# A change to a kernel

A Trainium2 kernel in raw Bass for eight cores. Each change is traced through the code before it is run; then its result is given, and at the end why.

## The inputs

The reference program's inputs, by name, type and shape, before any split over the cores:

~~~text
L0_attn_x: float32 [8, 4096, 1024]
L0_attn_Wg: float32 [1536, 1024]
L0_attn_Wi: float32 [1536, 1024]
L0_attn_conv_w: float32 [1536, 1, 4]
L0_attn_conv_b: float32 [1536]
L0_attn_lru_Wi: float32 [1536, 1536]
L0_attn_lru_bi: float32 [1536]
L0_attn_lru_Wg: float32 [1536, 1536]
L0_attn_lru_bg: float32 [1536]
L0_attn_lam: float32 [1536]
L0_attn_Wo: float32 [1024, 1536]
L0_ffn_W_r: float32 [1024, 1024]
L0_ffn_W_k: float32 [1024, 1024]
L0_ffn_W_v: float32 [1024, 1024]
L0_ffn_mu_r: float32 [1024]
L0_ffn_mu_k: float32 [1024]
~~~

## The kernel

This version passes the check below. Parts that the changes do not touch are left out, as marked.

~~~python
import numpy as np
import concourse.bass as bass
import concourse.mybir as mybir
from contextlib import ExitStack
from concourse.bass_utils import run_bass_kernel_spmd
F32 = mybir.dt.float32
BF16 = mybir.dt.bfloat16
F16 = mybir.dt.float16
AF = mybir.ActivationFunctionType
ALU = mybir.AluOpType
D, H = 1024, 1536
ND, NH = 8, 12
N_CORES = 8
T, HT, BT = 1024, 512, 128
NB = T // BT
XP = T + 16
UP = T + 4
RING = 7
LAG = 3
AHEAD = 2
N_U, N_XT, N_XTN, N_XA, N_TMP, N_AL, N_TT, N_TG = 2, 3, 2, 5, 2, 3, 3, 1
BATCHES = ((0, 2), (2, 4), (4, 6), (6, 8), (8, 10), (10, 11), (11, 12))
GEOM = {
    "wi": (NH, D), "wr": (ND, D), "wg": (NH, D),
    "lwi": (NH, H), "lwg": (NH, H),
# ... lines 26 to 32 stand in the diff
        if s < ND:
            step.append(("v", s))
        if s + AHEAD < ND:
# ... lines 36 to 60 stand in the diff
        o += [("wi", j, 2 * j), ("wg", j, 2 * j + 1)]
# ... lines 62 to 69 stand in the diff
WPOS = {(nm, j): i for i, (nm, j, _) in enumerate(WORDER)}
NKEPT = 2 * NH + ND + 2 * NH
KEPT = ("wi", "wg", "wk", "lwi", "lwg")
# ... lines 73 to 78 stand in the diff
    out_d = nc.dram_tensor("out", [D, S], F32, kind="ExternalOutput")
    cvec_d = nc.dram_tensor("cvec", [128, 112], F32, kind="ExternalInput")
    w_in = {nm: nc.dram_tensor(nm, [nb * 128, K], F32, kind="ExternalInput")
            for nm, (nb, K) in GEOM.items()}
    w_scr = {nm: nc.dram_tensor(nm + "_s", [GEOM[nm][0] * 128, GEOM[nm][1]], BF16,
                                kind="Internal") for nm in KEPT}
    stack = ExitStack()
    def sb(name, shape, dt):
        return stack.enter_context(nc.sbuf_tensor(name, shape, dt))
    xn = [sb(f"xn{i}", [128, ND * XP], BF16) for i in range(2)]
    xs = sb("xs", [128, ND * T], BF16)
    ka = sb("ka", [128, ND * T], BF16)
    y = sb("y", [128, NH * T], BF16)
    gg = sb("gg", [128, NH * T], BF16)
    u = sb("u", [128, N_U * UP], BF16)
    hist = sb("hist", [128, NH * 4], BF16)
    ring = sb("ring", [128, RING * H], BF16)
    xt = sb("xt_sb", [128, N_XT * D], F32)
    xtn = sb("xtn", [128, N_XTN * D], BF16)
    xa = sb("xa", [128, N_XA * T], F32)
    tmp = sb("tmp", [128, N_TMP * T], F32)
    al = sb("al", [128, N_AL * T], F32)
    sh = sb("sh", [128, T], F32)
    tt = sb("tt", [128, N_TT * T], F16)
    tg = sb("tg", [128, N_TG * T], F16)
    cv = sb("cv", [128, 112], F32)
    ident = sb("ident", [128, 128], BF16)
    sc = sb("sc", [128, 4 * NH + 2 * ND], F32)
    s_half, bi_h, bg_h, hc = (sc[:, k * NH:(k + 1) * NH] for k in range(4))
    omu = sc[:, 4 * NH:]
    cb = sb("cb", [128, 2], F32)
    bst = sb("bst", [128, 2 * 12], F32)
    mv = sb("mv", [128, NB * 2], F32)
# ... lines 112 to 126 stand in the diff
    p = sem("p")
    p_t = sem("p_t")
    g_id = sem("g_id")
    g_xtn = sem("g_xtn")
    v_ms = sem("v_ms")
    v_bs = sem("v_bs")
# ... lines 133 to 139 stand in the diff
    v_xk = sem("v_xk")
    v_halo = sem("v_halo")
    v_ig = sem("v_ig")
    v_xb = sem("v_xb")
    v_scan = sem("v_scan")
    v_hc = sem("v_hc")
    v_gh = sem("v_gh")
    v_e = sem("v_e")
    v_xe = sem("v_xe")
    v_o = sem("v_o")
    a_c = sem("a_c")
    a_sd = sem("a_sd")
    a_xtn = sem("a_xtn")
    a_ev = sem("a_ev")
    a_hr = sem("a_hr")
    a_u = sem("a_u")
    a_w3 = sem("a_w3")
    a_hs = sem("a_hs")
    a_re = sem("a_re")
    a_ka = sem("a_ka")
    a_gg = sem("a_gg")
    a_sr = sem("a_sr")
    a_sk = sem("a_sk")
    a_ti = sem("a_ti")
    a_tg = sem("a_tg")
    a_al = sem("a_al")
    a_sq = sem("a_sq")
    a_be = sem("a_be")
    a_tr = sem("a_tr")
    def half(buf, j, h):
        return buf[:, j * T + h * HT: j * T + (h + 1) * HT]
    def tile(buf, j):
        return buf[:, j * T:(j + 1) * T]
    def slot(buf, i, n):
        return buf[:, (i % n) * T:(i % n + 1) * T]
    def xnv(c, j, lo, n):
        b = j * XP + 16 + lo
        return xn[c % 2][:, b:b + n]
    def xn_tiles(c, lo, hi, col, n):
        return xn[c % 2].rearrange("p (j n) -> p j n", j=ND)[:, lo:hi, col:col + n]
    def uv(j, lo, n):
        b = (j % N_U) * UP + lo
        return u[:, b:b + n]
    def tokens(c, b):
        if c == 0 and b >= N_XT:
            return xa[:, (b - N_XT) * D:(b - N_XT + 1) * D]
        s = b if c == 0 else (NB * (c - 1) + b) % N_XT
        return xt[:, s * D:(s + 1) * D]
    def normal(b):
        return xtn[:, (b % N_XTN) * D:(b % N_XTN + 1) * D]
    def wslot(c, m):
        return (NW * c + m) % RING
    def wview(c, nm, j):
        s = wslot(c, WPOS[nm, j])
        return ring[:, s * H: s * H + GEOM[nm][1]]
    def landed(n, slots):
        return 16 * (n // slots + 1)
    def tokens_landed(e, c, b):
        if c == 0:
            e.wait_ge(d_f[b], 16)
# ... lines 200 to 242 stand in the diff
            if n < 0:
                c, n = c - 1, n + NP
            if c < 0:
                return
            if n < P_K:
                e.wait_ge(a_gg if n % 2 else a_w3, 12 * c + n // 2 + 1)
            elif n < P_L:
                e.wait_ge(a_re, 8 * c + n - P_K + 1)
# ... lines 251 to 258 stand in the diff
                e.wait_ge(d_w[wslot(c, m)], landed(NW * c + m, RING))
                banks_free(c, n)
            w = wview(c, nm, j)
            nk = GEOM[nm][1] // 128
            for k in range(nk):
                if j == 0 and h == 0 and ready is not None:
                    ready(k)
                mm = e.matmul(psum[n % 4][:, h * HT:(h + 1) * HT],
                              w[:, k * 128:(k + 1) * 128], moving(k, h),
                              start=(k == 0), stop=(k == nk - 1))
# ... lines 269 to 301 stand in the diff
                          lambda k: e.wait_ge(v_xk, 8 * c + k + 1))
            for j in range(NH):
                for h in range(2):
                    group(c, P_L + 2 * j, "lwi", j, h, lambda k, h: half(y, k, h),
                          lambda k: e.wait_ge(v_y, 12 * c + k + 1))
# ... lines 307 to 316 stand in the diff
                        elif kind == "v":
                            group(c, n, "wv", j, h, lambda k, h: half(ka, k, h),
                                  lambda k: e.wait_ge(a_ka, 8 * c + k + 1))
                        else:
                            group(c, n, "wo", j, h, lambda k, h: half(gg, k, h),
                                  lambda k: e.wait_ge(v_gh, 12 * c + k + 1))
    def vector_program(e):
        def stats(c, b):
            i = NB * c + b
            st = bst[:, 12 * (i % 2):12 * (i % 2) + 12]
            tokens_landed(e, c, b)
            if i >= 2:
                e.wait_ge(v_mv, i - 1)
            for k in range(2):
                e.bn_stats(st[:, 6 * k:6 * k + 6], tokens(c, b)[:, k * 512:(k + 1) * 512]
                           ).then_inc(v_bs, 1)
            if c > 0:
                e.wait_ge(a_sd, ln_set(c - 1, b))
                e.wait_ge(v_ln, ln_set(c - 1, b))
            e.wait_ge(v_bs, 2 * i + 2)
            e.bn_aggr(mv[:, 2 * b:2 * b + 2], st).then_inc(v_mv, 1)
        def scales(c, lo, hi):
            e.wait_ge(v_mv, NB * c + hi)
            e.wait_ge(a_sd, ln_set(c, lo))
            if c > 0:
                for b in range(lo, hi):
                    normalized(e, c - 1, b)
            e.reciprocal(rstd[:, lo:hi], sd[:, lo:hi]).then_inc(v_rs, 1)
            e.wait_ge(v_rs, ln_set(c, lo))
            e.scalar_tensor_tensor(nmr[:, lo:hi], mv[:, 2 * lo:2 * hi:2], -1.0,
                                   rstd[:, lo:hi], ALU.mult, ALU.mult
                                   ).then_inc(v_ln, 1)
        def shift_k(c, j):
            e.wait_ge(a_sk, 8 * c + j + 1)
            e.scalar_tensor_tensor(tile(xs, j), xnv(c, j, 0, T), cv[:, 104 + j:105 + j],
                                   sh[:, :], ALU.mult, ALU.add).then_inc(v_xk, 1)
        def shift_r(c, j):
            e.wait_ge(a_sr, 8 * c + j + 1)
            e.scalar_tensor_tensor(tile(xs, j), xnv(c, j, 0, T), cv[:, 96 + j:97 + j],
                                   sh[:, :], ALU.mult, ALU.add).then_inc(v_xr, 1)
        def conv(c, j):
            i = 12 * c + j
            t = slot(tmp, j, N_TMP)
            e.wait_ge(a_w3, i + 1)
            for tap in (2, 1):
                if tap == 1:
                    e.wait_ge(v_cc, 2 * i + 1)
                e.scalar_tensor_tensor(t, uv(j, tap, T),
                                       cv[:, 4 * j + tap:4 * j + tap + 1], t,
                                       ALU.mult, ALU.add).then_inc(v_cc, 1)
            e.wait_ge(v_cc, 2 * i + 2)
            e.scalar_tensor_tensor(tile(y, j), uv(j, 0, T), cv[:, 4 * j:4 * j + 1], t,
                                   ALU.mult, ALU.add).then_inc(v_y, 1)
        def recur(c, j):
            i = 12 * c + j
            b = slot(tmp, j, N_TMP)
            e.wait_ge(a_be, i + 1)
            e.scalar_tensor_tensor(b, slot(tt, 20 * c + j, N_TT), 1.0, b,
                                   ALU.add, ALU.mult).then_inc(v_ig, 1)
            e.wait_ge(v_ig, i + 1)
            e.tensor_mul(b, b, tile(y, j)).then_inc(v_xb, 1)
            e.wait_ge(v_xb, i + 1)
            if c > 0:
                e.wait_ge(v_hc, 12 * (c - 1) + j + 1)
            e.tensor_tensor_scan(b, slot(al, j, N_AL), b, hc[:, j:j + 1],
                                 ALU.mult, ALU.add).then_inc(v_scan, 1)
            e.wait_ge(v_scan, i + 1)
            e.tensor_copy(hc[:, j:j + 1], b[:, T - 1:T]).then_inc(v_hc, 1)
            e.wait_ge(a_gg, i + 1)
# ... lines 386 to 392 stand in the diff
            else:
                e.wait_ge(v_gh, 12 * c + 12)
            e.wait_ge(a_tr, r + 1)
            e.wait_ge(p, NG * c + pair_done(n))
            e.scalar_tensor_tensor(t, slot(tt, 20 * c + 12 + j, N_TT), 1.0,
                                   psum[n % 4][:, :], ALU.add, ALU.mult
                                   ).then_inc(v_e, 1)
            e.wait_ge(v_e, r + 1)
            e.wait_ge(d_xa[r % N_XA], landed(r, N_XA))
            a = slot(xa, r, N_XA)
# ... lines 403 to 416 stand in the diff
        e.memset(cb[:, 0:1], 0.25 * 1.000001).then_inc(v_ms, 1)
        e.memset(cb[:, 1:2], 1e-5).then_inc(v_ms, 1)
        e.memset(hc, 0.0).then_inc(v_ms, 1)
# ... lines 420 to 432 stand in the diff
                conv(c, j)
                if j < ND:
                    shift_k(c, j)
            if not last:
                e.tensor_copy(xn_tiles(c + 1, 0, ND, 15, 1),
# ... lines 438 to 446 stand in the diff
                recur(c, j)
                if j + 2 < ND:
# ... lines 449 to 483 stand in the diff
                e.wait_ge(v_rs, ln_set(c - 1, hi - 1))
            e.activation(sd[:, lo:hi], mv[:, 2 * lo + 1:2 * hi:2], AF.Sqrt,
                         bias=cb[:, 1:2]).then_inc(a_sd, 1)
        def shift_k(c, j):
            if j >= 1:
                e.wait_ge(v_xk, 8 * c + j)
            elif c > 0:
                e.wait_ge(v_xr, 8 * c)
                e.wait_ge(v_halo, c)
            for h in range(2):
                xn_landed(e, c, h)
            e.activation(sh[:, :], xnv(c, j, -1, T), AF.Copy,
                         scale=omu[:, ND + j:ND + j + 1]).then_inc(a_sk, 1)
        def shift_r(c, j):
            if j >= 1:
                e.wait_ge(v_xr, 8 * c + j)
            else:
                e.wait_ge(v_xk, 8 * c + 8)
            e.activation(sh[:, :], xnv(c, j, -1, T), AF.Copy,
                         scale=omu[:, j:j + 1]).then_inc(a_sr, 1)
        def evict_u(c, j):
            i = 12 * c + j
            n = 2 * j
            if j >= N_U:
                e.wait_ge(v_y, i - N_U + 1)
            elif c > 0:
                e.wait_ge(v_y, 12 * c)
            if c > 0:
                e.wait_ge(a_hs, 12 * (c - 1) + j + 1)
            e.activation(uv(j, 0, 3), hist[:, 4 * j:4 * j + 3], AF.Copy
                         ).then_inc(a_hr, 1)
            e.wait_ge(p, NG * c + pair_done(n))
            e.activation(uv(j, 3, T), psum[n % 4][:, :], AF.Copy).then_inc(a_u, 1)
            if j >= N_TMP:
                e.wait_ge(v_y, i - N_TMP + 1)
            elif c > 0:
                e.wait_ge(v_xe, 8 * c)
            e.activation(slot(tmp, j, N_TMP), psum[n % 4][:, :], AF.Identity,
                         bias=cv[:, 48 + j:49 + j], scale=cv[:, 4 * j + 3:4 * j + 4]
# ... lines 523 to 525 left out
            e.activation(hist[:, 4 * j:4 * j + 3], uv(j, T, 3), AF.Copy
                         ).then_inc(a_hs, 1)
        def gelu(c, j):
            n = 2 * j + 1
            e.wait_ge(p, NG * c + pair_done(n))
            e.activation(tile(gg, j), psum[n % 4][:, :], AF.Gelu).then_inc(a_gg, 1)
        def square_k(c, j):
            i = 8 * c + j
            n = P_K + j
            t = slot(al, i % 2, N_AL)
            e.wait_ge(p, NG * c + pair_done(n))
            if j >= 2:
                e.wait_ge(a_ka, i - 1)
            elif c > 0:
                e.wait_ge(v_scan, 12 * c)
            e.activation(t, psum[n % 4][:, :], AF.Relu).then_inc(a_re, 1)
            e.wait_ge(a_re, i + 1)
            e.activation(tile(ka, j), t, AF.Square, scale=0.7071067811865476
                         ).then_inc(a_ka, 1)
        def tt_free(n):
# ... lines 546 to 551 left out
            else:
                e.wait_ge(v_e, 8 * c + k - 12 + 1)
        def gates(c, j):
            i = 12 * c + j
            n = P_L + 2 * j
            tt_free(20 * c + j)
            e.wait_ge(p, NG * c + pair_done(n))
            e.activation(slot(tt, 20 * c + j, N_TT), psum[n % 4][:, :], AF.Tanh,
                         bias=bi_h[:, j:j + 1], scale=0.5).then_inc(a_ti, 1)
            if i >= N_TG:
                e.wait_ge(a_al, i - N_TG + 1)
            e.wait_ge(p, NG * c + pair_done(n + 1))
            e.activation(slot(tg, i, N_TG), psum[(n + 1) % 4][:, :], AF.Tanh,
                         bias=bg_h[:, j:j + 1], scale=0.5).then_inc(a_tg, 1)
            if i >= N_AL:
                e.wait_ge(v_scan, i - N_AL + 1)
                e.wait_ge(a_sq, i - N_AL + 1)
            if j < N_AL:
                e.wait_ge(a_ka, 8 * c + 8)
            e.wait_ge(a_tg, i + 1)
            sh_j = s_half[:, j:j + 1]
            e.activation(slot(al, j, N_AL), slot(tg, i, N_TG), AF.Exp, bias=sh_j,
                         scale=sh_j).then_inc(a_al, 1)
        def root(c, j):
            i = 12 * c + j
            b = slot(tmp, j, N_TMP)
            e.wait_ge(a_al, i + 1)
            if j >= N_TMP:
                e.wait_ge(v_gh, i - N_TMP + 1)
                e.wait_ge(v_hc, i - N_TMP + 1)
            else:
                e.wait_ge(v_y, 12 * c + 12)
            e.activation(b, slot(al, j, N_AL), AF.Square).then_inc(a_sq, 1)
            e.wait_ge(a_sq, i + 1)
# ... lines 586 to 616 stand in the diff
                evict_u(c, j)
# ... lines 618 to 635 stand in the diff
                    if j < ND:
# ... lines 637 to 663 stand in the diff
                            ALU.mult, ALU.add).then_inc(g_xtn, 1)
        for c in range(NCH):
# ... lines 666 to 677 stand in the diff
                    src = w_in[nm]
                else:
                    src = w_scr[nm]
                    if c == 1:
# ... lines 682 to 687 stand in the diff
            if n >= N_XT:
                normalized(e, *divmod(NB + n - N_XT, NB))
            else:
                normalized(e, 0, n)
# ... lines 692 to 701 stand in the diff
                e.wait_ge(d_o[r % N_XA], landed(r - N_XA, N_XA))
            e.dma_start(slot(xa, r, N_XA),
                        x_d.ap()[j * 128:(j + 1) * 128, c * T:(c + 1) * T]
                        ).then_inc(d_xa[r % N_XA], 16)
        def store_out(c, j):
            r = 8 * c + j
            a = slot(xa, r, N_XA)
            o = out_d.ap()[j * 128:(j + 1) * 128, c * T:(c + 1) * T]
            e.wait_ge(v_o, r + 1)
            if r + 1 < 8 * NCH:
                e.dma_start(o, a).then_inc(d_o[r % N_XA], 16)
                return
            e.dma_start(o[:, :HT], a[:, :HT]).then_inc(d_o[r % N_XA], 16)
            e.wait_ge(v_o, r + 2)
            e.dma_start(o[:, HT:], a[:, HT:]).then_inc(d_o[r % N_XA], 16)
        def store_weights(lo, hi):
            for m in range(lo, hi):
                nm, j, _ = WORDER[m]
                e.wait_ge(d_w[m % RING], landed(m, RING))
                e.dma_start(w_scr[nm].ap()[j * 128:(j + 1) * 128, :],
                            wview(0, nm, j)).then_inc(d_s[m % RING], 16)
        e.dma_start(cv[:], cvec_d.ap()[:, :]).then_inc(d_cv, 16)
        for b in range(NB):
            e.dma_start(tokens(0, b), xt_d.ap()[b * BT:(b + 1) * BT, :]
                        ).then_inc(d_f[b], 16)
        for c in range(NCH):
            last = c + 1 == NCH
            if c == 0:
                store_weights(0, NH)
            if not last:
                for b in range(N_XT):
# ... lines 733 to 756 stand in the diff
                    if j + N_XA < ND:
                        load_residual(c, j + N_XA)
        for s in range(N_XA):
            n = len(range(s, 8 * NCH, N_XA)) + ((8 * NCH - 1) % N_XA == s)
            e.wait_ge(d_o[s], 16 * n)
    with nc.Block() as blk:
        blk.tensor(tensor_program)
        blk.scalar(scalar_program)
        blk.vector(vector_program)
        blk.gpsimd(gpsimd_program)
        blk.sync(sync_program)
    return nc
def _blk(W, nb, K):
    a = np.asarray(W, dtype=np.float32).reshape(nb, 128, K // 128, 128)
    a = a.transpose(0, 3, 2, 1)
    return np.ascontiguousarray(a.reshape(nb * 128, K))
def make_inputs(x_b, Wg, Wi, conv_w, conv_b, lru_Wi, lru_bi, lru_Wg, lru_bg,
                lam, Wo, W_r, W_k, W_v, mu_r, mu_k):
    cv = np.zeros((128, 112), np.float32)
    cv[:, 0:48] = np.asarray(conv_w, np.float32).reshape(NH, 128, 4) \
        .transpose(1, 0, 2).reshape(128, 48)
    cv[:, 48:60] = np.asarray(conv_b, np.float32).reshape(NH, 128).T
    cv[:, 60:72] = np.asarray(lam, np.float32).reshape(NH, 128).T
    cv[:, 72:84] = np.asarray(lru_bi, np.float32).reshape(NH, 128).T
    cv[:, 84:96] = np.asarray(lru_bg, np.float32).reshape(NH, 128).T
    cv[:, 96:104] = np.asarray(mu_r, np.float32).reshape(ND, 128).T
    cv[:, 104:112] = np.asarray(mu_k, np.float32).reshape(ND, 128).T
    shared = {
        "cvec": cv,
        "wg": _blk(Wg, NH, D),
        "wi": _blk(Wi, NH, D),
        "lwi": _blk(lru_Wi, NH, H),
        "lwg": _blk(lru_Wg, NH, H),
        "wo": _blk(Wo, ND, H),
        "wr": _blk(W_r, ND, D),
        "wk": _blk(W_k, ND, D),
        "wv": _blk(W_v, ND, D),
# ... lines 794 to 798 left out
def kernel(L0_attn_x, L0_attn_Wg, L0_attn_Wi, L0_attn_conv_w, L0_attn_conv_b,
# ... lines 800 to 806 left out
    for b in range(B):
        in_maps.append(make_inputs(
# ... lines 809 to 813 left out
    out = np.stack([np.ascontiguousarray(np.asarray(r["out"]).T)
                    for r in res.results], axis=0)
    return out.astype(np.float32)
~~~

## The check

Each version is built for the chip and then run in the instruction-level simulator with its race detector on. The run must end, and the outputs must be finite and agree with the reference within bounds. A version can fail by a data race, a semaphore race, a deadlock, NaN or inf, wrong values, a read of memory that it has not written, or a refusal by the build. The simulator fills memory that was never written with NaN and refuses most reads of bytes that still belong to an earlier tile. The race detector takes semaphore waits and drains, with what follows from them, as order. Queue order serves between TensorE's matmuls and transposes, except in the row-tile case below; on another engine it does not order a compute instruction's write after an earlier compute instruction's read, whatever the distance. It also counts as data races, when nothing orders them, two engines on one PSUM bank and 32-partition quadrant, reads included; two matmuls from different row tiles of one tiling mode into one bank and quadrant; and two Pool instructions in which different Q7 cores both read or both write the same 16 partitions, the cores being counted from each operand's start partition. A wait on an engine's compute instruction covers its earlier compute instructions. Most reads of SBUF or PSUM bytes last written under another tensor's name are refused, padding included.

## Change 1, to the kernel above

~~~diff
--- before.py
+++ after.py
@@ -26,7 +26,7 @@
     "wk": (ND, D), "wv": (ND, D), "wo": (ND, H),
 }
 P_K, P_L, P_TAIL = 24, 32, 56
-def tail_steps():
+def tail_steps(last):
     steps = [[("r", j) for j in range(AHEAD)]]
     for s in range(ND + LAG):
         step = []
@@ -36,25 +36,27 @@
             step.append(("r", s + AHEAD))
         if s >= LAG:
             step.append(("o", s - LAG))
+        if not last and 1 <= s < 1 + NB:
+            step.append(("t", s - 1))
         steps.append(step)
     return steps
-TAIL = tail_steps()
-LN_SETS = ((0, 3), (3, 4), (4, 7), (7, 8))
-P_T = {}
-for _step in TAIL:
-    for _t in _step:
-        P_T[_t] = P_TAIL + len(P_T)
-T_P = {n: t for t, n in P_T.items()}
-NP = P_TAIL + len(P_T)
+TAILS = {last: tail_steps(last) for last in (False, True)}
+LN_FIRST = ((0, 1), (1, 3), (3, 5), (5, 7), (7, 8))
+LN_SETS = ((0, 3), (3, 4), (4, 5), (5, 6), (6, 7), (7, 8))
+A_ORDER = [(k, j, h) for h in range(2) for j in range(2) for k in "ug"]
+A_ORDER += [(k, j, h) for j in range(2, NH) for h in range(2) for k in "ug"]
+P_TS = {}
+for _last, _steps in TAILS.items():
+    _all = [t for _step in _steps for t in _step]
+    P_TS[_last] = {t: P_TAIL + i for i, t in enumerate(_all)}
+NP = P_TAIL + len(P_TS[False])
 NG = 2 * NP
-def first_done(n):
+def half_done(n, h):
     if n < P_K:
-        return 4 * (n // 2) + n % 2 + 1
-    return 2 * n + 1
+        return A_ORDER.index(("ug"[n % 2], n // 2, h)) + 1
+    return 2 * n + h + 1
 def pair_done(n):
-    if n < P_K:
-        return 4 * (n // 2) + n % 2 + 3
-    return 2 * n + 2
+    return half_done(n, 1)
 def weight_order():
     o = []
     for j in range(NH):
@@ -62,8 +64,8 @@
     o += [("wk", j, P_K + j) for j in range(ND)]
     for j in range(NH):
         o += [("lwi", j, P_L + 2 * j), ("lwg", j, P_L + 2 * j + 1)]
-    for step in TAIL:
-        o += [("w" + kind, j, P_T[kind, j]) for kind, j in step]
+    for step in TAILS[True]:
+        o += [("w" + kind, j, (kind, j)) for kind, j in step]
     return o
 WORDER = weight_order()
 NW = len(WORDER)
@@ -73,6 +75,8 @@
 def build_program(S):
     NCH = S // T
     assert S % T == 0
+    def p_t_of(c, kind, j):
+        return P_TS[c + 1 == NCH][kind, j]
     nc = bass.Bass("TRN2", target_bir_lowering=False)
     x_d = nc.dram_tensor("x", [D, S], F32, kind="ExternalInput")
     xt_d = nc.dram_tensor("xt", [S, D], F32, kind="ExternalInput")
@@ -112,15 +116,14 @@
     sd = sb("sd", [128, NB], F32)
     rstd = sb("rstd", [128, NB], F32)
     nmr = sb("nmr", [128, NB], F32)
-    psum = [stack.enter_context(nc.psum_tensor(f"pb{i}", [128, T], F32))
-            for i in range(4)]
+    pb = stack.enter_context(nc.psum_tensor("pb", [128, 4 * T], F32))
+    psum = [pb[:, i * T:(i + 1) * T] for i in range(4)]
     def sem(name):
         return stack.enter_context(nc.semaphore("sem_" + name))
     d_cv = sem("d_cv")
     d_f = [sem(f"d_f{b}") for b in range(NB)]
     d_w = [sem(f"d_w{s}") for s in range(RING)]
     d_xt = [sem(f"d_xt{s}") for s in range(N_XT)]
-    d_tp = [sem(f"d_tp{s}") for s in range(N_XTN)]
     d_xa = [sem(f"d_xa{s}") for s in range(N_XA)]
     d_o = [sem(f"d_o{s}") for s in range(N_XA)]
     d_s = [sem(f"d_s{s}") for s in range(RING)]
@@ -133,7 +136,6 @@
     v_mv = sem("v_mv")
     v_rs = sem("v_rs")
     v_ln = sem("v_ln")
-    v_ev = sem("v_ev")
     v_cc = sem("v_cc")
     v_y = sem("v_y")
     v_xr = sem("v_xr")
@@ -200,43 +202,23 @@
         else:
             n = NB * (c - 1) + b
             e.wait_ge(d_xt[n % N_XT], landed(n, N_XT))
-    def on_gpsimd(b):
-        return b in (1, 3, 5)
     def normalized(e, c, b):
-        i = NB * c + b
-        if c == 0 and on_gpsimd(b):
-            e.wait_ge(g_xtn, (b + 1) // 2)
-        elif c == 0:
-            e.wait_ge(a_xtn, len([t for t in range(b + 1) if not on_gpsimd(t)]))
+        if c == 0:
+            e.wait_ge(g_xtn, b + 1)
         else:
-            e.wait_ge(a_xtn, i + 1 - 3)
-    def on_vector(b):
-        return b in (2, 5)
-    EV = {}
-    for b in range(NB):
-        EV[b] = 1 + len([t for t in EV if on_vector(t) == on_vector(b)])
-    def first_evicted(e, b):
-        e.wait_ge(v_ev if on_vector(b) else a_ev, EV[b])
-    def evict_first(e, b):
-        e.wait_ge(p_t, b + 1)
-        src = psum[2 + b % 2].rearrange("p (j n) -> p j n", j=ND)
-        dst = xn_tiles(0, 0, ND, 16 + b * BT, BT)
-        if on_vector(b):
-            e.tensor_copy(dst, src).then_inc(v_ev, 1)
-        else:
-            e.activation(dst, src, AF.Copy).then_inc(a_ev, 1)
+            e.wait_ge(a_xtn, NB * (c - 1) + b + 1)
+    def first_banks(b):
+        banks = pb.rearrange("p (b j n) -> p b j n", b=8, j=4)
+        if b < 4:
+            lo = 4 + 2 * (b % 2)
+            return banks[:, lo:lo + 2]
+        return banks[:, 1:4:2]
     def ln_set(c, b):
-        if c == 0:
-            return b + 1
-        return NB + 4 * (c - 1) + [lo <= b < hi for lo, hi in LN_SETS].index(True) + 1
+        sets = LN_SETS if c else LN_FIRST
+        n = [lo <= b < hi for lo, hi in sets].index(True) + 1
+        return n if c == 0 else len(LN_FIRST) + len(LN_SETS) * (c - 1) + n
     def xn_landed(e, c, h):
-        if c == 0:
-            for b in ((2, 3), (5, 7))[h]:
-                first_evicted(e, b)
-            return
-        for b in (4 * h + 2, 4 * h + 3):
-            n = NB * (c - 1) + b
-            e.wait_ge(d_tp[n % N_XTN], landed(n, N_XTN))
+        e.wait_ge(a_ev, 8 * c + 4 * h + 4)
     def tensor_program(e):
         def banks_free(c, n):
             n -= 4
@@ -251,8 +233,11 @@
             elif n < P_TAIL:
                 e.wait_ge(a_tg if n % 2 else a_ti, 12 * c + (n - P_L) // 2 + 1)
             else:
-                kind, j = T_P[n]
-                e.wait_ge({"r": a_tr, "v": v_e, "o": v_o}[kind], 8 * c + j + 1)
+                kind, j = [t for t, m in P_TS[c + 1 == NCH].items() if m == n][0]
+                if kind == "t":
+                    e.wait_ge(a_ev, 8 * (c + 1) + j + 1)
+                else:
+                    e.wait_ge({"r": a_tr, "v": v_e, "o": v_o}[kind], 8 * c + j + 1)
         def group(c, n, nm, j, h, moving, ready):
             if h == 0:
                 m = WPOS[nm, j]
@@ -269,33 +254,42 @@
             mm.then_inc(p, 1)
         def transpose_first(b):
             normalized(e, 0, b)
-            if b >= 2:
-                first_evicted(e, b - 2)
+            if b >= 5:
+                e.wait_ge(a_ev, b)
+            elif b >= 2:
+                e.wait_ge(a_ev, b - 1)
             for j in range(ND):
-                mm = e.matmul(psum[2 + b % 2][:, j * BT:(j + 1) * BT],
+                mm = e.matmul(first_banks(b)[:, j // 4, j % 4, :],
                               normal(b)[:, j * 128:(j + 1) * 128], ident[:, :],
                               start=True, stop=True)
             mm.then_inc(p_t, 1)
+        def transpose(c, n, b):
+            normalized(e, c + 1, b)
+            banks_free(c, n)
+            for j in range(ND):
+                mm = e.matmul(psum[n % 4][:, j * 128:(j + 1) * 128],
+                              normal(b)[:, j * 128:(j + 1) * 128], ident[:, :],
+                              start=True, stop=True)
+                if j % 4 == 3:
+                    mm.then_inc(p, 1)
         e.wait_ge(g_id, 2)
         for b in range(4):
             transpose_first(b)
         for c in range(NCH):
-            for j in range(NH):
-                for h in range(2):
-                    if j == 0:
-                        xn_landed(e, c, h)
-                    group(c, 2 * j, "wi", j, h,
-                          lambda k, h: xnv(c, k, h * HT, HT), None)
-                    if c == 0 and j == 0 and h == 0:
+            for kind, j, h in A_ORDER:
+                if j == 0 and kind == "u":
+                    xn_landed(e, c, h)
+                if c == 0 and h == 0 and j < 2:
+                    first = 2 * j + (kind == "g")
+                    if first == 1:
                         transpose_first(4)
+                    elif first == 2:
                         transpose_first(5)
-                    group(c, 2 * j + 1, "wg", j, h,
-                          lambda k, h: xnv(c, k, h * HT, HT), None)
-                    if c == 0 and j == 0 and h == 0:
                         transpose_first(6)
+                    elif first == 3:
                         transpose_first(7)
-                        first_evicted(e, 5)
-                        first_evicted(e, 7)
+                group(c, 2 * j + (kind == "g"), "wi" if kind == "u" else "wg", j, h,
+                      lambda k, h: xnv(c, k, h * HT, HT), None)
             for j in range(ND):
                 for h in range(2):
                     group(c, P_K + j, "wk", j, h, lambda k, h: half(xs, k, h),
@@ -307,10 +301,13 @@
                 for h in range(2):
                     group(c, P_L + 2 * j + 1, "lwg", j, h,
                           lambda k, h: half(y, k, h), None)
-            for step in TAIL:
+            for step in TAILS[c + 1 == NCH]:
                 for kind, j in step:
+                    n = p_t_of(c, kind, j)
+                    if kind == "t":
+                        transpose(c, n, j)
+                        continue
                     for h in range(2):
-                        n = P_T[kind, j]
                         if kind == "r":
                             group(c, n, "wr", j, h, lambda k, h: half(xs, k, h),
                                   lambda k: e.wait_ge(v_xr, 8 * c + k + 1))
@@ -386,7 +383,7 @@
             e.tensor_mul(tile(gg, j), tile(gg, j), b).then_inc(v_gh, 1)
         def gated(c, j):
             r = 8 * c + j
-            n = P_T["v", j]
+            n = p_t_of(c, "v", j)
             t = slot(tmp, j, N_TMP)
             if j >= N_TMP:
                 e.wait_ge(v_xe, r - N_TMP + 1)
@@ -403,14 +400,14 @@
             e.tensor_add(a, a, t).then_inc(v_xe, 1)
         def output(c, j):
             r = 8 * c + j
-            n = P_T["o", j]
+            n = p_t_of(c, "o", j)
             a = slot(xa, r, N_XA)
             e.wait_ge(v_xe, r + 1)
             if r + 1 < 8 * NCH:
                 e.wait_ge(p, NG * c + pair_done(n))
                 e.tensor_add(a, a, psum[n % 4][:, :]).then_inc(v_o, 1)
                 return
-            e.wait_ge(p, NG * c + first_done(n))
+            e.wait_ge(p, NG * c + half_done(n, 0))
             e.tensor_add(a[:, :HT], a[:, :HT], psum[n % 4][:, :HT]).then_inc(v_o, 1)
             e.wait_ge(p, NG * c + pair_done(n))
             e.tensor_add(a[:, HT:], a[:, HT:], psum[n % 4][:, HT:]).then_inc(v_o, 1)
@@ -420,13 +417,13 @@
         e.memset(hist[:], 0.0).then_inc(v_ms, 1)
         e.memset(xn_tiles(0, 0, ND, 15, 1), 0.0).then_inc(v_ms, 1)
         e.wait_ge(v_ms, 5)
-        stats(0, 0)
+        due = []
         for b in range(NB):
-            if b + 1 < NB:
-                stats(0, b + 1)
-            scales(0, b, b + 1)
-            if b >= 1 and on_vector(b - 1):
-                evict_first(e, b - 1)
+            stats(0, b)
+            if due:
+                scales(0, *due.pop())
+            due += [t for t in LN_FIRST if t[1] == b + 1]
+        scales(0, *due.pop())
         for c in range(NCH):
             last = c + 1 == NCH
             for j in range(NH):
@@ -438,9 +435,6 @@
                               xn_tiles(c, 0, ND, 15 + T, 1)).then_inc(v_halo, 1)
                 for b in range(3):
                     stats(c + 1, b)
-                scales(c + 1, 0, 3)
-                stats(c + 1, 3)
-                scales(c + 1, 3, 4)
             shift_r(c, 0)
             shift_r(c, 1)
             for j in range(NH):
@@ -449,35 +443,44 @@
                     shift_r(c, j + 2)
                 if last:
                     continue
-                if j == 4:
-                    stats(c + 1, 4)
-                elif j == 5:
-                    stats(c + 1, 5)
-                    stats(c + 1, 6)
-                elif j == 7:
-                    scales(c + 1, 4, 7)
-                elif j == 10:
-                    stats(c + 1, 7)
-            for s, step in enumerate(TAIL):
+                if j == 9:
+                    scales(c + 1, 0, 3)
+            for s, step in enumerate(TAILS[last]):
                 for kind, j in step:
                     if kind == "v":
                         gated(c, j)
+                        if not last and 4 <= s <= NB:
+                            scales(c + 1, s - 1, s)
                     elif kind == "o":
                         output(c, j)
-                if not last and s == 1:
-                    scales(c + 1, 7, 8)
+                if not last and 3 <= s < NB:
+                    stats(c + 1, s)
     def scalar_program(e):
         def normalize(c, b):
-            i = NB * c + b
             e.wait_ge(v_ln, ln_set(c, b))
-            if i >= NB + N_XTN:
-                n = i - NB - N_XTN
-                e.wait_ge(d_tp[n % N_XTN], landed(n, N_XTN))
-            elif i >= N_XTN:
-                e.wait_ge(p_t, i - N_XTN + 1)
+            if b >= N_XTN:
+                e.wait_ge(p, NG * (c - 1) + pair_done(p_t_of(c - 1, "t", b - N_XTN)))
+            else:
+                e.wait_ge(p_t, NB)
             e.activation(normal(b), tokens(c, b), AF.Identity,
                          bias=nmr[:, b:b + 1], scale=rstd[:, b:b + 1]
                          ).then_inc(a_xtn, 1)
+        def evict_first(b):
+            e.wait_ge(p_t, b + 1)
+            dst = xn[0].rearrange("p (b j n) -> p b j n", b=2, j=4)
+            dst = dst[:, :, :, 16 + b * BT:16 + (b + 1) * BT]
+            if b < 4:
+                e.activation(dst, first_banks(b), AF.Copy).then_inc(a_ev, 1)
+                return
+            for k in range(2):
+                op = e.activation(dst[:, k], first_banks(b)[:, k], AF.Copy)
+            op.then_inc(a_ev, 1)
+        def evict_block(c, b):
+            n = p_t_of(c - 1, "t", b)
+            e.wait_ge(p, NG * (c - 1) + pair_done(n))
+            e.activation(xn_tiles(c, 0, ND, 16 + b * BT, BT),
+                         psum[n % 4].rearrange("p (j n) -> p j n", j=ND), AF.Copy
+                         ).then_inc(a_ev, 1)
         def deviation(c, lo, hi):
             e.wait_ge(v_mv, NB * c + hi)
             if c > 0:
@@ -586,31 +589,25 @@
             e.activation(b, b, AF.Sqrt, bias=cb[:, 0:1], scale=-0.25
                          ).then_inc(a_be, 1)
         def tanh_r(c, j):
-            n = P_T["r", j]
+            n = p_t_of(c, "r", j)
             tt_free(20 * c + 12 + j)
             e.wait_ge(p, NG * c + pair_done(n))
             e.activation(slot(tt, 20 * c + 12 + j, N_TT), psum[n % 4][:, :], AF.Tanh,
                          scale=0.5).then_inc(a_tr, 1)
         e.wait_ge(d_cv, 16)
         e.wait_ge(v_ms, 5)
-        e.activation(s_half, cv[:, 60:72], AF.Exp).then_inc(a_c, 1)
-        e.wait_ge(a_c, 1)
-        e.activation(s_half, s_half, AF.Ln, bias=1.0).then_inc(a_c, 1)
-        e.wait_ge(a_c, 2)
-        e.activation(s_half, s_half, AF.Copy, scale=-4.0).then_inc(a_c, 1)
+        e.activation(sd[:, 0:1], cb[:, 1:2], AF.Sqrt).then_inc(a_c, 1)
         e.activation(bi_h, cv[:, 72:84], AF.Copy, scale=0.5).then_inc(a_c, 1)
         e.activation(bg_h, cv[:, 84:96], AF.Copy, scale=0.5).then_inc(a_c, 1)
-        e.activation(omu, cv[:, 96:112], AF.Copy, scale=-1.0, bias=1.0
-                     ).then_inc(a_c, 1)
-        e.wait_ge(a_c, 6)
-        deviation(0, 0, 1)
-        for b in range(NB + 1):
-            if b + 1 < NB:
-                deviation(0, b + 1, b + 2)
-            if b < NB and not on_gpsimd(b):
-                normalize(0, b)
-            if b > 0 and not on_vector(b - 1):
-                evict_first(e, b - 1)
+        e.activation(omu, cv[:, 96:112], AF.Copy, scale=-1.0, bias=1.0).then_inc(a_c, 1)
+        e.wait_ge(a_c, 4)
+        for lo, hi in LN_FIRST:
+            deviation(0, lo, hi)
+            for b in range(lo - 2, hi - 2):
+                if b >= 0:
+                    evict_first(b)
+        evict_first(NB - 2)
+        evict_first(NB - 1)
         for c in range(NCH):
             last = c + 1 == NCH
             for j in range(NH):
@@ -618,18 +615,15 @@
                 gelu(c, j)
                 if j < ND:
                     shift_k(c, j)
+            if c == 0:
+                e.activation(s_half, cv[:, 60:72], AF.Exp).then_inc(a_c, 1)
+                e.wait_ge(a_c, 5)
+                e.activation(s_half, s_half, AF.Ln, bias=1.0).then_inc(a_c, 1)
+                e.wait_ge(a_c, 6)
+                e.activation(s_half, s_half, AF.Copy, scale=-4.0).then_inc(a_c, 1)
+                e.wait_ge(a_c, 7)
             for j in range(ND):
                 square_k(c, j)
-                if last:
-                    continue
-                if j == 2:
-                    deviation(c + 1, 0, 3)
-                elif 3 <= j < 6:
-                    normalize(c + 1, j - 3)
-                elif j == 6:
-                    deviation(c + 1, 3, 4)
-                elif j == 7:
-                    normalize(c + 1, 3)
             for lo, hi in BATCHES:
                 for j in range(lo, hi):
                     gates(c, j)
@@ -637,27 +631,27 @@
                         shift_r(c, j)
                 for j in range(lo, hi):
                     root(c, j)
-                if last:
-                    continue
-                if hi == 8:
-                    deviation(c + 1, 4, 7)
-                elif hi == 10:
-                    normalize(c + 1, 4)
-                elif hi == 12:
-                    deviation(c + 1, 7, 8)
-            for s, step in enumerate(TAIL):
+                if hi == 10 and not last:
+                    deviation(c + 1, 0, 3)
+            for s, step in enumerate(TAILS[last]):
                 for kind, j in step:
                     if kind == "r":
                         tanh_r(c, j)
-                if not last and 2 <= s < 5:
-                    normalize(c + 1, s + 3)
+                if last:
+                    continue
+                if 4 <= s <= NB:
+                    deviation(c + 1, s - 1, s)
+                if 1 <= s <= NB:
+                    normalize(c + 1, s - 1)
+                if 2 <= s <= NB + 1:
+                    evict_block(c + 1, s - 2)
     def gpsimd_program(e):
         e.memset(ident[:], 1.0).then_inc(g_id, 1)
         e.wait_ge(g_id, 1)
         e.affine_select(ident[:], ident[:], [[-1, 128]], ALU.is_equal, 0.0, base=0,
                         channel_multiplier=1).then_inc(g_id, 1)
         def normalize_first(b):
-            e.wait_ge(v_ln, b + 1)
+            e.wait_ge(v_ln, ln_set(0, b))
             if b >= N_XTN:
                 e.wait_ge(p_t, b - N_XTN + 1)
             e.tensor_scalar(normal(b), tokens(0, b), rstd[:, b:b + 1], nmr[:, b:b + 1],
@@ -666,12 +660,14 @@
             for m, (nm, j, _) in enumerate(WORDER):
                 i = NW * c + m
                 s = wslot(c, m)
-                if c == 0 and m < 3:
-                    normalize_first((1, 3, 5)[m])
-                    e.wait_ge(d_f[(2, 4, 7)[m]], 16)
+                if c == 0 and m < 5:
+                    e.wait_ge(d_f[(0, 2, 4, 6, 7)[m]], 16)
                 if i >= RING:
                     cb_, mb = divmod(i - RING, NW)
-                    e.wait_ge(p, NG * cb_ + pair_done(WORDER[mb][2]))
+                    n = WORDER[mb][2]
+                    if mb >= NKEPT:
+                        n = p_t_of(cb_, *n)
+                    e.wait_ge(p, NG * cb_ + pair_done(n))
                     if cb_ == 0 and mb < NKEPT:
                         e.wait_ge(d_s[s], landed(mb, RING))
                 if c == 0 or m >= NKEPT:
@@ -682,6 +678,10 @@
                         e.wait_ge(d_s[m % RING], landed(m, RING))
                 e.dma_start(wview(c, nm, j), src.ap()[j * 128:(j + 1) * 128, :]
                             ).then_inc(d_w[s], 16)
+                if c == 0 and m < RING:
+                    normalize_first(m)
+                    if m + 1 == RING:
+                        normalize_first(NB - 1)
     def sync_program(e):
         def load_tokens(c, b):
             n = NB * (c - 1) + b
@@ -692,10 +692,6 @@
             t0 = c * T + b * BT
             e.dma_start(tokens(c, b), xt_d.ap()[t0:t0 + BT, :]
                         ).then_inc(d_xt[n % N_XT], 16)
-        def transpose_block(c, b):
-            normalized(e, c, b)
-            e.dma_start_transpose(xn_tiles(c, 0, ND, 16 + b * BT, BT), normal(b)
-                                  ).then_inc(d_tp[b % N_XTN], 16)
         def load_residual(c, j):
             r = 8 * c + j
             if r >= N_XA:
@@ -733,24 +729,14 @@
                     load_tokens(c + 1, b)
             if c == 0:
                 store_weights(NH, 2 * NH + ND)
-            if not last:
-                for b in range(NB // 2):
-                    transpose_block(c + 1, b)
-                    load_tokens(c + 1, b + N_XT)
-                    if c == 0:
-                        store_weights(2 * NH + ND + 2 * b, 2 * NH + ND + 2 * b + 2)
             if c == 0:
-                store_weights(2 * NH + ND + NB, NKEPT)
-                normalized(e, 0, 5)
-                normalized(e, 0, 7)
+                store_weights(2 * NH + ND, NKEPT)
+                normalized(e, 0, NB - 1)
             for i in range(N_XA):
                 load_residual(c, i)
-            for s, step in enumerate(TAIL):
-                if not last and s == 0:
-                    transpose_block(c + 1, 4)
-                    load_tokens(c + 1, NB - 1)
-                elif not last and 2 <= s < 5:
-                    transpose_block(c + 1, s + 3)
+            for s, step in enumerate(TAILS[last]):
+                if not last and 1 <= s <= NB - N_XT:
+                    load_tokens(c + 1, s - 1 + N_XT)
                 if s > LAG:
                     j = s - LAG - 1
                     store_out(c, j)
~~~

### Trace

1. Hunks in order.
- `tail_steps(last)` adds ("t", s-1) transposes. `TAILS`, `P_TS`, `LN_FIRST`, a new `LN_SETS`, `A_ORDER` and `half_done` replace the old tables.
- Tail entries of `WORDER` carry (kind, j).
- PSUM becomes one tensor `pb` with four slices. `d_tp` and `v_ev` go.
- `normalized`, `ln_set` and `xn_landed` are rewritten; `first_banks` is added.
- Tensor: new `transpose`, interleaved phase A. Vector: set-wise `scales`, no eviction.
- Scalar: `evict_first`, `evict_block`, `s_half` moved. GpSimd normalizes all of chunk 0. Sync loses its DMA transposes.

2. Numbering of `p`. Phase A has 48 groups, n=0..23, in `A_ORDER`: u0h0, g0h0, u1h0, g1h0, u0h1, g0h1, u1h1, g1h1, then u2h0, g2h0, u2h1, g2h1. So `pair_done(0)`=5, `pair_done(3)`=8, and `pair_done(4)`=11. Each transpose increments at `j % 4 == 3`, twice, which matches 2n+2. A non-last tail has 32 entries, so NP=88 and NG=176. The last chunk has 24, but nothing follows it, so `NG * c` holds. 88 is a multiple of 4, so banks continue across chunks.

3. Tail map: r0 56, r1 57, v0 58, r2 59, v1 60, r3 61, t0 62, v2 63, r4 64, t1 65, v3 66, r5 67, o0 68, t2 69, v4 70, r6 71, o1 72, t3 73, v5 74, r7 75, o2 76, t4 77, v6 78, o3 79, t5 80, v7 81, o4 82, t6 83, o5 84, t7 85, o6 86, o7 87. The enumerated step is one above the builder's s, so t(s-2) is in step s. That matches `evict_block(c + 1, s - 2)` for s=2..9.

4. Do the chunk-0 banks clash? `first_banks` gives 2 KiB banks 4,5 or 6,7 for b<4 and banks 1,3 afterwards. Transposes 2 and 3 wait `a_ev` 1 and 2, the evictions of 0 and 1. Transpose 4 takes fresh banks. 5, 6 and 7 wait `a_ev` 5, 6 and 7, the block before each. u0h0 and g0h0 write banks 0 and 2; u1h0 and g1h0 write 4 and 6, freed by `xn_landed` (`a_ev`>=4). u0h1 and g0h1 write 1 and 3 only after `a_ev`>=8. The skill page on PSUM says reads colliding in one bank and quadrant count too; no pair here shares a bank unordered. For b>=4 there are two activations with one increment on the second, and a wait on it covers the first.

5. Does start-up circle? Vector: stats 0, 1, scales(0,1), stats 2, 3, scales(1,3), stats 4, 5, scales(3,5), stats 6, 7, scales(5,7), scales(7,8). Scalar: deviations (0,1) and (1,3), evict 0, deviation (3,5), evict 1, 2, deviation (5,7), evict 3, 4, deviation (7,8), evict 5, 6, 7. Evict 0 needs set 1 only. Evict 2 needs set 2. Evict 3 needs set 3, whose deviation came earlier. Evict 4 needs transpose 4, which follows u0h0, which needs `a_ev`>=4 and weight 0. GpSimd normalizes block m after weight m for m up to 6, and block 7 right after block 6, before weight 7; block 6 waits `p_t`>=5, reached with weight 0 loaded, and block 7 waits `p_t`>=6, reached with weight 1. No cycle.

6. Is the early `sd[:, 0:1]` Sqrt unordered with `deviation(0, 0, 1)`? `a_c`>=4 stands between them: four increments, Sqrt included. `cb` is covered by `v_ms`. `s_half` then takes 5, 6, 7 with `e.wait_ge(a_c, 7)` before the gates; its columns are apart from `bi_h` and `hc`.

7. Set counts. `v_rs`, `v_ln` and `a_sd` rise once per set: 5 in chunk 0, then 6 per chunk. `ln_set(1,0)`=6, `ln_set(1,3)`=7, `ln_set(1,7)`=11, `ln_set(2,0)`=12. `deviation(1,3,4)` waits `v_rs` at `ln_set(0,3)`=3, the reciprocal that read sd column 3. `scales` waits for the old normalization of each block before overwriting rstd and nmr. `stats` waits `a_sd` and `v_ln` of the old set before rewriting mv.

8. Can the tail deadlock? Scalar step s does tanh_r, deviation(s-1), normalize(s-1), evict(s-2).
- Before it: deviation(0,3) follows root 9; vector's scales follow recur 9.
- s=2: t0 (62) needs normalize 0 and gated(0) for bank slice 2; both are earlier.
- s=4: r5 needs bank of v2, gated at s=3. Deviation(3) needs stats(3), vector s=3, whose tokens sync loads at s=1 after `a_xtn` for block 0. Scales(3) follows gated(3), whose v3 needs evict 0. Normalize(3) needs t1. Evict 2 needs t2, behind o0, whose bank needs tanh 4. Nothing points forward.
- s=5: o1 waits output(0), behind scales(3), already fed by deviation(3).
- s=6: gated(5) needs residual 5, loaded by sync at s=4 after `store_out` 0; sync's preceding token load 6 waits normalize(3), scalar s=4.
- s=8: stats(7) is at vector s=7, its tokens loaded at sync s=5 after normalize(4). v7 (81) needs evict 4, t6 needs output(3).
- s=9: o5 needs evict 5, t7 needs gated(7). o7 needs evict 6. The next chunk's g0 waits `a_ev` for t7.

9. `xtn` reuse: `normalize` with b<2 waits only `e.wait_ge(p_t, NB)`. For chunk 2, block 0, the last reader of slot 0 is t6 in chunk 0. Scalar's own `evict_block(1, 6)` waited on that p value earlier, so the write is ordered after the read. For chunk 1 `p_t`>=8 covers it.

10. `xn` reuse: `evict_block(c+1, b)` writes the buffer of chunk c-1. Its p wait comes from the tail of chunk c, where r groups waited all `v_xr` of c, later on Vector than the shift_r of c-1; phase A matmuls of c-1 are earlier on TensorE. The halo at column 15 is outside columns 16 on.

11. Tokens: `load_tokens` for n>=3 waits normalized(divmod(n+5, 8)). n=3 gives (1,0), n=8 gives (1,5), consistent with `a_xtn` counting from chunk 1. n<3 waits `g_xtn`. Residuals into xa wait `g_xtn`>=8.

12. Weights: four ring slots are held at once in early phase A, out of 7. `WORDER` tail follows `TAILS[True]`, the same w order as the longer tail; `p_t_of(cb_, *n)` unpacks only when mb>=NKEPT=56. The sync stores to m=55 need landings that depend on no later sync work.

13. Operand legality: each matmul output is 128 fp32 columns within one bank. The evictions are ScalarE reads of PSUM, allowed, with bf16 outputs in SBUF. The b<4 pattern has three free dimensions at most. `pb` is 16 KiB per partition, which the Trainium skill's PSUM page gives as the whole of it. No printed line uses a removed name.

14. No fault is found. The riskiest new access is transposes 4 to 7 into banks 1 and 3 during phase A, closed by `a_ev`>=b and by `xn_landed` before u0h1; next is the xtn write of blocks 0 and 1, closed by `evict_block`'s wait. The forecast is that it passes, with the remaining doubt on tail ordering.

Verdict before the run: it passes the check (chance of passing: 88 in 100).

### Result

The version passed the check. It also gave the right result on a Trainium2 chip.

## Why change 1 passed

A near version deadlocked:

~~~text
DeadlockException: Deadlock detected!
simulate(): machine quiescent with 5 timeline(s) still parked — deadlock:
  Core 0: PL waits for DVE, DVE waits for ACT, ACT waits for PE, PE waits for PL.
  Core 0: PL is stuck at I-10691 (EventSemaphore, just before kernel.py:647): sem_v_ln (Sem146) is 4 and must be >= 5. DVE I-9147 (TensorScalarPtr, kernel.py:331) would add 1, but comes 3 instructions after I-9144, where DVE is stuck; 9 more instructions would add to it.
[cut]
~~~

From that version to this one (the hunks that bear on the fault; 21 others are left out):

~~~diff
--- before.py
+++ after.py
@@ -642,5 +652,5 @@
                         channel_multiplier=1).then_inc(g_id, 1)
         def normalize_first(b):
-            e.wait_ge(v_ln, b + 1)
+            e.wait_ge(v_ln, ln_set(0, b))
             if b >= N_XTN:
                 e.wait_ge(p_t, b - N_XTN + 1)
~~~

The easiest place to break was the start-up, where `LN_FIRST` groups eight blocks into five sets, so `v_ln` rises only 5 times in chunk 0. Each wait on it must count sets, as `e.wait_ge(v_ln, ln_set(0, b))` now does: block 4 lies in (3, 5), so it waits for 3.

The near version kept `e.wait_ge(v_ln, b + 1)`, right in the kernel before the change because chunk 0 then had one set per block. With sets, block 4 demands 5, the set (7, 8). That is the message's PL wait: `sem_v_ln` is 4 and must be >= 5.

The missing add, I-9147, is likely the last instruction of `scales(0, 7, 8)`. I-9144, three earlier, then fits its wait on `a_sd`. The rest is likely this: ScalarE issues `deviation(0, 7, 8)` only after `evict_first(4)`, which waits `p_t` >= 5; TensorE's transpose 4 waits `g_xtn` >= 5; that is GpSimd's block 4. This matches the printed ring PL, DVE, ACT, PE.

With `ln_set(0, 4)` = 3 the set needed is finished before `deviation(0, 5, 7)`, and the ring opens. The rule, that a wait must not need an increment that lies behind itself, comes from the code's order and the message. The same kernel was also right on a chip.

The trace in hindsight. Step 5 decided it: it walked the start-up loop set by set, with "Evict 3 needs set 3" and no cycle; step 7 gave the five sets. Neither quotes `ln_set(0, b)` in `normalize_first`, the line on which the near version fails.

Step 14 is false in "transposes 4 to 7 into banks 1 and 3 during phase A, closed by `a_ev`>=b": transpose 4 takes the `elif` and waits `a_ev` >= 3; only 5, 6 and 7 wait for b. It is safe because, as step 4 says, its banks are fresh, and `xn_landed` had already required 4.

Step 13 is too wide in "each matmul output is 128 fp32 columns": that holds for the transposes, while each matmul in `group` writes `HT` = 512 fp32 columns, which is still exactly one bank.

The recounted tail map and its bank dependencies in steps 3 and 8 hold. The result settles the doubt on tail ordering for the tested run.

To carry over. When per-block semaphore increments are merged into sets, recompute every wait that counted blocks, on every engine, and walk the start-up ring with the new counts.
